# Layer 0 expert-bias term moved from a plain float32 matmul to a stacked hi/lo float32r matmul, with routing weights and biases split and stacked on VectorE and GpSimd

A Trainium2 kernel in raw Bass, reviewed for correctness before it was run.

## The reference

~~~python
import numpy as np
import jax
import jax.numpy as jnp
def _softmax(x, axis=-1):
    return jax.nn.softmax(x, axis=axis)
def _gelu(x):
    return jax.nn.gelu(x, approximate=True)
def _silu(x):
    return jax.nn.silu(x)
def _sigmoid(x):
    return jax.nn.sigmoid(x)
def _layernorm(x, axis=-1, eps=1e-05):
    m = jnp.mean(x, axis=axis, keepdims=True)
    v = jnp.var(x, axis=axis, keepdims=True)
    return (x - m) / jnp.sqrt(v + eps)
def _scatter_add(tgt, idx, src, axis=0):
    return tgt.at[idx].add(src)
def _segment_sum(src, seg, n):
    return jax.ops.segment_sum(src, seg, n)
kernel_name = 'mk_flamingo_gated_d2_seqx_r8_6593bd'
def setup_inputs(seed: int=0):
    np.random.seed(seed)
    _w = jnp.asarray
    def _rec_inputs():
        import jax
        import jax.numpy as jnp
        _rk = jax.random.key(seed)
        x = -0.000125 + 0.9999 * jax.random.normal(jax.random.fold_in(_rk, 1), (8, 128, 256), jnp.float32)
        _lenS = 128 - jax.random.randint(jax.random.fold_in(_rk, 7), (8,), 0, max(1, 128 // 4) + 1, jnp.int32)
        _lenS2 = 128 - jax.random.randint(jax.random.fold_in(_rk, 8), (8,), 0, max(1, 128 // 4) + 1, jnp.int32)
        _ctx_2048P = jax.random.normal(jax.random.fold_in(_rk, 11), (8, 16, 256), jnp.float32)
        _ctx_2048c = jax.random.dirichlet(jax.random.fold_in(_rk, 511), 0.3 * jnp.ones((16,), jnp.float32), (8, 128))
        _ctx_2048t = jnp.einsum('bsk,bkd->bsd', _ctx_2048c, _ctx_2048P)
        _ctx_2048t = _ctx_2048t * jax.lax.rsqrt(jnp.mean(jnp.square(_ctx_2048t)) + 1e-12) * 0.953939
        ctx_2048 = -0.000514642 + 1.00011 * (_ctx_2048t + 0.3 * jax.random.normal(jax.random.fold_in(_rk, 611), (8, 128, 256), jnp.float32))
        _validS = jnp.arange(128)[None, :] < _lenS[:, None]
        _validS2 = jnp.arange(128)[None, :] < _lenS2[:, None]
        _causal = jnp.tril(jnp.ones((128, 128), dtype=bool))
        mask_BxS2_bk0 = jnp.logical_not(jnp.broadcast_to(_validS2[:, :], (8, 128)))
        _g = jax.random.normal(jax.random.fold_in(_rk, 9001), (2, 2), jnp.float32)
        _g = jnp.sign(_g) * jnp.maximum(jnp.abs(_g), 1.0) + (_g == 0) * 1.0
        g_xattn = _g[0]
        g_ffn = _g[1]
        return (x, ctx_2048, mask_BxS2_bk0, g_xattn, g_ffn)
    x, ctx_2048, mask_BxS2_bk0, g_xattn, g_ffn = _rec_inputs()
    def _L0_xattn_setup():
        import jax, jax.numpy as jnp
        import numpy as np
        key = jax.random.key(seed)
        k1, k2, k3 = jax.random.split(key, 3)
        B, S, D, M = (8, 256, 256, 128)
        hidden_states = jax.random.normal(k1, (B, S, D), dtype=jnp.float32)
        memory_tokens = jax.random.normal(k2, (B, M, D), dtype=jnp.float32)
        memory_mask = jax.random.randint(k3, (B, M), 0, 2).astype(jnp.bool_)
        return {'hidden_states': hidden_states, 'memory_tokens': memory_tokens, 'memory_mask': memory_mask}
    _L0_xattn_all = _L0_xattn_setup()
    _L0_xattn_in = {k: v for k, v in _L0_xattn_all.items() if k in ()}
    del _L0_xattn_all
    def _L0_ffn_setup():
        import jax, jax.numpy as jnp
        import numpy as np
        B, S, D, F, E, K = (2, 256, 256, 1024, 8, 2)
        key = jax.random.key(seed)
        k0, k1, k2, k3 = jax.random.split(key, 4)
        scale = lambda k, shape, fan_in: jax.random.normal(k, shape, jnp.float32) * fan_in ** (-0.5)
        return {'inputs': jax.random.normal(k0, (B, S, D), jnp.float32), 'gate_w': scale(k1, (D, E), D), 'gate_b': jnp.zeros((E,), jnp.float32), 'w1': scale(k2, (E, D, F), D), 'b1': jnp.zeros((E, F), jnp.float32), 'w2': scale(k3, (E, F, D), F), 'b2': jnp.zeros((E, D), jnp.float32)}
    _L0_ffn_all = _L0_ffn_setup()
    _L0_ffn_in = {k: v for k, v in _L0_ffn_all.items() if k in ('gate_w', 'gate_b', 'w1', 'b1', 'w2', 'b2')}
    del _L0_ffn_all
    def _L1_xattn_setup():
        import jax, jax.numpy as jnp
        import numpy as np
        from math import sqrt
        key = jax.random.key(seed)
        kq, kk, kv = jax.random.split(key, 3)
        B, D, N = (8, 128, 256)
        Q = jax.random.normal(kq, (B, D, N), dtype=jnp.float32)
        K = jax.random.normal(kk, (B, D, N), dtype=jnp.float32)
        V = jax.random.normal(kv, (B, D, N), dtype=jnp.float32)
        return {'Q': Q, 'K': K, 'V': V}
    _L1_xattn_all = _L1_xattn_setup()
    _L1_xattn_in = {k: v for k, v in _L1_xattn_all.items() if k in ()}
    del _L1_xattn_all
    def _L1_ffn_setup():
        import jax, jax.numpy as jnp
        import numpy as np
        B, S, H = (2, 64, 256)
        E, I, K = (64, 176, 6)
        NS = 2
        SH_I = I * NS
        key = jax.random.key(seed)
        ks = jax.random.split(key, 6)
        s = 0.02
        return {'hidden_states': jax.random.normal(ks[0], (B, S, H), jnp.float32), 'gate_w': jax.random.normal(ks[1], (E, H), jnp.float32) * s, 'experts_w1': jax.random.normal(ks[2], (E, I, H), jnp.float32) * s, 'experts_w2': jax.random.normal(ks[3], (E, H, I), jnp.float32) * s, 'shared_gate_up': jax.random.normal(ks[4], (2 * SH_I, H), jnp.float32) * s, 'shared_down': jax.random.normal(ks[5], (H, SH_I), jnp.float32) * s}
    _L1_ffn_all = _L1_ffn_setup()
    _L1_ffn_in = {k: v for k, v in _L1_ffn_all.items() if k in ('gate_w', 'experts_w1', 'experts_w2', 'shared_gate_up', 'shared_down')}
    del _L1_ffn_all
    return {'x': x, 'ctx_2048': ctx_2048, 'mask_BxS2_bk0': mask_BxS2_bk0, 'g_xattn': g_xattn, 'g_ffn': g_ffn, 'L0_ffn_gate_w': _L0_ffn_in['gate_w'], 'L0_ffn_gate_b': _L0_ffn_in['gate_b'], 'L0_ffn_w1': _L0_ffn_in['w1'], 'L0_ffn_b1': _L0_ffn_in['b1'], 'L0_ffn_w2': _L0_ffn_in['w2'], 'L0_ffn_b2': _L0_ffn_in['b2'], 'L1_ffn_gate_w': _L1_ffn_in['gate_w'], 'L1_ffn_experts_w1': _L1_ffn_in['experts_w1'], 'L1_ffn_experts_w2': _L1_ffn_in['experts_w2'], 'L1_ffn_shared_gate_up': _L1_ffn_in['shared_gate_up'], 'L1_ffn_shared_down': _L1_ffn_in['shared_down']}
def reference(x, ctx_2048, mask_BxS2_bk0, g_xattn, g_ffn, L0_ffn_gate_w, L0_ffn_gate_b, L0_ffn_w1, L0_ffn_b1, L0_ffn_w2, L0_ffn_b2, L1_ffn_gate_w, L1_ffn_experts_w1, L1_ffn_experts_w2, L1_ffn_shared_gate_up, L1_ffn_shared_down):
    import jax
    import jax.numpy as jnp
    def _L0_xattn_ref(hidden_states, memory_tokens, memory_mask):
        import jax, jax.numpy as jnp
        import numpy as np
        B, S, D = hidden_states.shape
        scale = 1.0 / jnp.sqrt(jnp.asarray(D, hidden_states.dtype))
        scores = jnp.einsum('bsd,bmd->bsm', hidden_states, memory_tokens) * scale
        neg_inf = jnp.asarray(-1e+30, scores.dtype)
        scores = jnp.where(memory_mask[:, None, :], scores, neg_inf)
        attn = jax.nn.softmax(scores, axis=-1)
        readout = jnp.einsum('bsm,bmd->bsd', attn, memory_tokens)
        valid_b = jnp.any(memory_mask, axis=-1)
        out = jnp.where(valid_b[:, None, None], readout, jnp.zeros_like(readout))
        return out
    def _L0_ffn_ref(inputs, gate_w, gate_b, w1, b1, w2, b2):
        import jax, jax.numpy as jnp
        import numpy as np
        B, S, D, F, E, K = (2, 256, 256, 1024, 8, 2)
        x = inputs.reshape(-1, inputs.shape[-1])
        n = x.shape[0]
        gate_probs = jax.nn.softmax(x @ gate_w + gate_b, axis=-1)
        weights, selected = jax.lax.top_k(gate_probs, K)
        weights = weights / jnp.sum(weights, axis=-1, keepdims=True)
        comb = jnp.zeros((n, E), x.dtype).at[jnp.arange(n)[:, None], selected].set(weights)
        h = jax.nn.gelu(jnp.einsum('nd,edf->enf', x, w1) + b1[:, None, :])
        expert_out = jnp.einsum('enf,efd->end', h, w2) + b2[:, None, :]
        out = jnp.einsum('ne,end->nd', comb, expert_out)
        return out.reshape(inputs.shape[:-1] + (out.shape[-1],))
    def _L1_xattn_ref(Q, K, V):
        import jax, jax.numpy as jnp
        import numpy as np
        from math import sqrt
        dk = Q.shape[1]
        x = jnp.einsum('bdn,bdm->bnm', Q, K) / sqrt(dk)
        score = jax.nn.sigmoid(x)
        out = jnp.einsum('bvn,bnm->bvm', V, score)
        return out
    def _L1_ffn_ref(hidden_states, gate_w, experts_w1, experts_w2, shared_gate_up, shared_down):
        import jax, jax.numpy as jnp
        import numpy as np
        B, S, H = (2, 64, 256)
        E, I, K = (64, 176, 6)
        NS = 2
        SH_I = I * NS
        orig_shape = hidden_states.shape
        x = hidden_states.reshape(-1, orig_shape[-1])
        router_logits = x @ gate_w.T
        probs = jax.nn.softmax(router_logits, axis=-1)
        topk_w, topk_idx = jax.lax.top_k(probs, K)
        topk_w = topk_w / jnp.sum(topk_w, axis=-1, keepdims=True)
        combine = jnp.sum(jax.nn.one_hot(topk_idx, E, dtype=x.dtype) * topk_w[..., None], axis=1)
        h = jax.nn.silu(jnp.einsum('th,eih->tei', x, experts_w1))
        y = jnp.einsum('tei,ehi->teh', h, experts_w2)
        routed_out = jnp.einsum('teh,te->th', y, combine)
        gu = x @ shared_gate_up.T
        g, u = jnp.split(gu, 2, axis=-1)
        shared_out = jax.nn.silu(g) * u @ shared_down.T
        return (routed_out + shared_out).reshape(orig_shape)
    x = x + jnp.tanh(g_xattn[0]) * _L0_xattn_ref(_layernorm(x, axis=-1), ctx_2048, mask_BxS2_bk0)
    x = x + jnp.tanh(g_ffn[0]) * _L0_ffn_ref(_layernorm(x, axis=-1), L0_ffn_gate_w, L0_ffn_gate_b, L0_ffn_w1, L0_ffn_b1, L0_ffn_w2, L0_ffn_b2)
    x = x + jnp.tanh(g_xattn[1]) * _L1_xattn_ref(_layernorm(x, axis=-1), ctx_2048, ctx_2048)
    x = x + jnp.tanh(g_ffn[1]) * _L1_ffn_ref(_layernorm(x, axis=-1), L1_ffn_gate_w, L1_ffn_experts_w1, L1_ffn_experts_w2, L1_ffn_shared_gate_up, L1_ffn_shared_down)
    return x
_drawn_inputs = setup_inputs
def setup_inputs(seed=0):
    import zlib
    import numpy as np
    out = dict(_drawn_inputs(seed))
    spreads = {'g_ffn': (-1.0, 0.6),
     'L0_ffn_gate_b': (0.0, 0.71),
     'L0_ffn_b1': (0.0, 0.8),
     'L0_ffn_b2': (0.0, 0.684)}
    factors = {'L1_ffn_gate_w': 8.0,
     'L1_ffn_experts_w1': 8.0,
     'L1_ffn_experts_w2': 8.0,
     'L1_ffn_shared_gate_up': 8.0,
     'L1_ffn_shared_down': 8.0}
    for name, (base, spread) in spreads.items():
        noise = np.random.default_rng([zlib.crc32(name.encode()), seed]).standard_normal(out[name].shape)
        drawn = base * np.exp(spread * noise) if base else spread * noise
        out[name] = jnp.asarray(drawn.astype(out[name].dtype))
    for name, factor in factors.items():
        out[name] = (out[name] * factor).astype(out[name].dtype)
    return out
~~~

## The kernel before

This version passed the check below.

Parts that the change does not touch are left out, as marked.

~~~python
import concourse.bass as bass
from concourse import mybir
from contextlib import ExitStack
F32 = mybir.dt.float32
F32R = mybir.dt.float32r
U8 = mybir.dt.uint8
ALU = mybir.AluOpType
ACT = mybir.ActivationFunctionType
AX_X = mybir.AxisListType.X
P = 128
B, S, D = 8, 128, 256
KD = D // P
TOK = B * S
HALF = TOK // 2
PAIRS = B // 2
E0, F0, TOP0 = 8, 1024, 2
E1, I1, TOP1, SH1 = 64, 176, 6, 352
EPS = 1e-5
NEG = -1e30
ROUNDS = 8
CH0 = F0 // P
EPR0 = E0 // ROUNDS
EPR1 = E1 // ROUNDS
CH1 = EPR1 * I1 // P
SHC = -(-SH1 // P)
SLOTS = CH1
CSLOTS = 4
SPAN0 = CH0 // 2
UNIT = (2, 2, 1, 1)
DVE_FROM = (4, 6, 8, 8)
GROUPS_BEFORE = tuple(sum(B // u for u in UNIT[:n]) for n in range(4))
WARM = (12, 6, 8)
AHEAD = 2
STEPS0, STEPSH, STEPS1 = 2 * CH0 * ROUNDS, 2 * SHC, 2 * CH1 * ROUNDS
BASE_SH = STEPS0
BASE1 = STEPS0 + STEPSH
LAST = STEPS0 + STEPSH + STEPS1
WB_SH = CH0 * ROUNDS
WB1 = WB_SH + 2 * SHC
CREDIT = 2
def loads_before(layer, slot):
    if layer == 0:
        return 0
    return (ROUNDS if slot < CH0 else 0) + (1 if slot < 2 * SHC else 0)
def pieces(t):
# ... lines 46 to 54 left out
def flamingo_kernel(nc, x, ctx, ctx_t, mask, g_xattn, g_ffn, gate0, gate0_b, w0, b1, b2,
                    gate1, w1, w_shared, out):
    comb_rows = nc.dram_tensor("comb_rows", (2, E1, TOK), F32).ap()
    with ExitStack() as stack:
        def sb(name, shape, dt=F32):
            return stack.enter_context(nc.sbuf_tensor(name, shape, dt))
        def sem(name):
            return stack.enter_context(nc.semaphore(name))
# ... lines 63 to 69 left out
        mask_sb = sb("mask_sb", [P, B, S], U8)
        ident = sb("ident", [P, P])
        gains = sb("gains", [P, 4])
        tanh_g = sb("tanh_g", [P, 4])
        valid = sb("valid", [P, B])
        row_max = sb("row_max", [P, B])
        neg_max = sb("neg_max", [P, B])
        row_sum = sb("row_sum", [P, B])
        row_inv = sb("row_inv", [P, B])
        row_gain = sb("row_gain", [P, B])
        stats = sb("stats", [P, B, 6])
        mean_var = sb("mean_var", [P, B, 2])
        rstd = sb("rstd", [P, B])
        shift_n = sb("shift_n", [P, B])
        gate_sb = [sb("gate0_sb", [P, KD, E0]), sb("gate1_sb", [P, KD, E1])]
        gate_b_sb = sb("gate_b_sb", [E0, 1])
        b1_sb = sb("b1_sb", [P, WB_SH])
        b1_round = sb("b1_round", [P, CH0])
        b2_sb = sb("b2_sb", [E0, D])
        stage = sb("stage", [P, SLOTS, 2 * D])
        w_hi = sb("w_hi", [P, SLOTS, 2 * D], F32R)
        w_lo = sb("w_lo", [P, SLOTS, 2 * D], F32R)
        hid_hi = sb("hid_hi", [P, 2, HALF], F32R)
        hid_lo = sb("hid_lo", [P, 2, HALF], F32R)
        y_t = sb("y_t", [P, KD, TOK])
        masked = y_t[:, 0, :].rearrange("p (b s) -> p b s", b=B)
        probs = y_t[:, 1, :].rearrange("p (b s) -> p b s", b=B)
        shared_act = y_t[:, 0, :].rearrange("p (h t) -> p h t", h=2)
        shared_hid = y_t[:, 1, :].rearrange("p (h t) -> p h t", h=2)
        probs_t = sb("probs_t", [P, B, S])
        score1 = sb("score1", [P, 2, 2 * D])
        logit = sb("logit", [P, B * E1])
        expo = sb("expo", [P, B * E1])
        pext = [sb("pext0", [P, B, E0 + 8 - TOP0]), sb("pext1", [P, B, E1 + 8 - TOP1])]
        prep = [sb("prep0", [P, B, E0 + 8 - TOP0]), sb("prep1", [P, B, E1 + 8 - TOP1])]
        top8 = sb("top8", [P, B, 8])
        comb = sb("comb", [P, B, E1])
# ... lines 107 to 112 left out
        ps_h = [stack.enter_context(nc.psum_tensor(f"ps_h{i}", [P, HALF], F32)) for i in range(2)]
        ps_a = [stack.enter_context(nc.psum_tensor(f"ps_a{i}", [P, HALF], F32)) for i in range(2)]
        ps_o = [stack.enter_context(nc.psum_tensor(f"ps_o{i}", [P, HALF], F32)) for i in range(4)]
# ... lines 116 to 124 left out
        gains_ready, moments_ready, rstd_ready, scale_ready, xn_ready, xn_ready_dve = (
            sem(n) for n in ("gains_ready", "moments_ready", "rstd_ready", "scale_ready", "xn_ready", "xn_ready_dve"))
        xn_turned, xt_hi_ready = sem("xn_turned"), sem("xt_hi_ready")
        xn_t_ready_act, xn_t_ready_dve = sem("xn_t_ready_act"), sem("xn_t_ready_dve")
        xt_lo_ready = [sem("xt_lo_dve_ready"), sem("xt_lo_pool_ready")]
        score0_ready, max_ready, probs_ready, probs_turned, probs_t_ready, read0_ready = (
            sem(n) for n in ("score0_ready", "max_ready", "probs_ready", "probs_turned", "probs_t_ready", "read0_ready"))
        score1_done, score1_ready, read1_ready = (sem(n) for n in ("score1_done", "score1_ready", "read1_ready"))
        logits_done, shifted_ready, expo_ready, comb_ready, comb_turned, comb_t_ready, comb_out = (
            sem(n) for n in ("logits_done", "shifted_ready", "expo_ready", "comb_ready", "comb_turned", "comb_t_ready", "comb_out"))
        w_in = [sem(f"w_in{t}") for t in range(SLOTS)]
        w_split = sem("w_split")
        comb_in = [sem(f"comb_in{c}") for c in range(CSLOTS)]
        up_done, linear_done, act_done, mult_done, hi_done, lo_done, down_done = (
            sem(n) for n in ("up_done", "linear_done", "act_done", "mult_done", "hi_done", "lo_done", "down_done"))
        y_ready_act, y_ready_dve, y_turned, out_ready, stored = (
            sem(n) for n in ("y_ready_act", "y_ready_dve", "y_turned", "out_ready", "stored"))
        split_hi, bias_ready = sem("split_hi"), sem("bias_ready")
        gated, logit_t_ready = sem("gated"), sem("logit_t_ready")
        first_turned, first_spread_dve, first_spread_act = (
            sem(n) for n in ("first_turned", "first_spread_dve", "first_spread_act"))
        def wait_normed(engine, n, b):
            if b >= DVE_FROM[n]:
                engine.wait_ge(xn_ready_dve, sum(B - f for f in DVE_FROM[:n]) + b - DVE_FROM[n] + 1)
            else:
                engine.wait_ge(xn_ready, sum(DVE_FROM[:n]) + b + 1)
        def wait_turned(engine, n, q):
            if n == 0 or q < PAIRS // 2:
                engine.wait_ge(xn_t_ready_act, (0, PAIRS, PAIRS + PAIRS // 2)[n] + q + 1)
            else:
                engine.wait_ge(xn_t_ready_dve, PAIRS // 2 * (n - 2) + q + 1)
        block = stack.enter_context(nc.Block())
        @block.sync
        def _(sp):
            for q in range(PAIRS):
                sp.dma_start(xs[:, 2 * q:2 * q + 2, :], x[2 * q:2 * q + 2].rearrange("b s d -> s b d")).then_inc(x_in[q], 16)
            for q in range(PAIRS):
                sp.dma_start(ctx_tsb[:, 2 * q:2 * q + 2], ctx_t[:, 2 * q:2 * q + 2]).then_inc(ctx_t_in[q], 16)
            sp.dma_start(ctx_sb[:], ctx.rearrange("b s d -> s b d")).then_inc(ctx_in, 16)
            for dst, src in ((gate_sb[0][:], gate0), (gate_sb[1][:], gate1), (gate_b_sb[:], gate0_b.unsqueeze(1)),
                             (b1_sb[:], b1), (b2_sb[:], b2)):
                sp.dma_start(dst, src).then_inc(small_in, 16)
            def load_weights(block, t, split_no):
                if split_no is not None:
                    sp.wait_ge(w_split, split_no)
                sp.dma_start(stage[:, t, :], block).then_inc(w_in[t], 16)
            def spread0(i, part, steps_done):
                if steps_done is not None:
                    sp.wait_ge(mult_done, steps_done)
                sp.dma_start(comb_b[:, part, :], comb_rows[0, i].partition_broadcast(P)).then_inc(comb_in[part], 16)
            def spread1(i, t, steps_done):
                if steps_done is not None:
                    sp.wait_ge(mult_done, steps_done)
                for expert, first, end in pieces(t):
                    sp.dma_start(comb_b[first:end, t % CSLOTS, :],
                                 comb_rows1[i, expert].partition_broadcast(end - first)).then_inc(comb_in[t % CSLOTS], 16)
            def round0(i, first, last):
                for t in range(CH0):
                    if t % SPAN0 == 0 and not (first and t == 0):
# ... lines 184 to 189 left out
                    else:
                        load_weights(w1_v[0, t], t, i * CH0 + (t + 1))
            def round1(i, first, last):
                for t in range(CH1):
                    if t >= CSLOTS:
                        free = i * (2 * CH1) + (BASE1 + 2 * (t - CSLOTS + 1) + CREDIT)
                    elif first:
                        free = STEPS0 + CREDIT
                    else:
                        before = max(u for u in range(CH1) if u % CSLOTS == t)
                        free = (i - 1) * (2 * CH1) + (BASE1 + 2 * (before + 1) + CREDIT)
                    if not (first and t == 0):
                        spread1(i, t, free)
                    if not last:
                        load_weights(w1_v[i + 1, t], t, i * CH1 + (WB1 + t + 1))
            def send_comb(layer):
                experts = (E0, E1)[layer]
                sp.wait_ge(comb_t_ready, 2 * (layer + 1))
                sp.dma_start(comb_rows[layer, 0:experts, :], comb_t[0:experts, :]).then_inc(comb_out, 16)
                sp.wait_ge(comb_out, 16 * (layer + 1))
            w0_v = w0.rearrange("(i t) p n -> i t p n", t=CH0)
            w1_v = w1.rearrange("(i t) p n -> i t p n", t=CH1)
            comb_rows1 = comb_rows[1].rearrange("(i e) t -> i e t", e=EPR1)
            for t in range(CH0):
                load_weights(w0_v[0, t], t, None)
            for t in range(CH0, CH1):
                load_weights(w1_v[0, t], t, None)
            send_comb(0)
            round0(0, True, False)
            with sp.Fori(1, ROUNDS - 1) as i:
                round0(i, False, False)
            round0(ROUNDS - 1, False, True)
            for t in range(2 * SHC):
                load_weights(w1_v[0, t], t, WB_SH + t + 1)
# ... lines 224 to 228 left out
            for q in range(PAIRS):
                sp.wait_ge(out_ready, q + 1)
                sp.dma_start(out[2 * q:2 * q + 2].rearrange("b s d -> s b d"), xs[:, 2 * q:2 * q + 2, :]).then_inc(stored, 16)
            sp.wait_ge(stored, 16 * PAIRS)
        @block.gpsimd
        def _(pool):
            pool.memset(zero[:], 0.0).then_inc(const_ready, 1)
            pool.memset(ident[:], 0.0).then_inc(const_ready, 1)
            pool.memset(minus_half[:], -0.5).then_inc(const_ready, 1)
            pool.wait_ge(const_ready, 3)
            pool.affine_select(out=ident[:], in_=ident[:], compare_op=ALU.not_equal, fill=1.0, base=0,
                               pattern=[[-1, P]], channel_multiplier=1).then_inc(const_ready, 1)
            pool.memset(scratch[:, 0:1], 0.0).then_inc(act_done, CREDIT)
            pool.memset(scratch[:, 1:2], 0.0).then_inc(mult_done, CREDIT)
            pool.memset(scratch[:, 2:3], 0.0).then_inc(down_done, CREDIT)
            pool.memset(scratch[:, 3:4], 0.0).then_inc(lo_done, CREDIT)
            def split(t, loads, block_no, free_after):
                pool.wait_ge(w_in[t], 16 * loads)
                if free_after is not None:
                    pool.wait_ge(down_done, free_after)
                pool.tensor_tensor(w_hi[:, t, :], stage[:, t, :], zero[:].broadcast_to([P, 2 * D]), ALU.add).then_inc(split_hi, 1)
                pool.wait_ge(split_hi, block_no + 1)
                pool.tensor_tensor(w_lo[:, t, :], stage[:, t, :], w_hi[:, t, :].bitcast(F32), ALU.subtract
                                   ).then_inc(w_split, 1)
            def after_step(step):
                return step + 1 + CREDIT
            def lower_norm(n, q):
                pool.wait_ge(xt_hi_ready, PAIRS * n + q + 1)
                cols = slice(q * 2 * S, (q + 1) * 2 * S)
                pool.tensor_tensor(xt_lo[:, :, cols], xn_t[:, :, cols], xt_hi[:, :, cols].bitcast(F32),
                                   ALU.subtract).then_inc(xt_lo_ready[1], 1)
            def scales(n, q):
                part = slice(UNIT[n] * q, UNIT[n] * (q + 1))
                pool.wait_ge(moments_ready, GROUPS_BEFORE[n] + q + 1)
                pool.tensor_tensor(rstd[:, part], mean_var[:, part, 1], minus_half[:, 0:UNIT[n]], ALU.pow
                                   ).then_inc(rstd_ready, 1)
                pool.wait_ge(rstd_ready, GROUPS_BEFORE[n] + q + 1)
                pool.tensor_tensor(shift_n[:, part], mean_var[:, part, 0], rstd[:, part], ALU.mult
                                   ).then_inc(scale_ready, 1)
            for q in range(PAIRS):
                scales(0, q)
            for t in range(AHEAD):
                split(t, 1, t, None)
            for q in range(PAIRS):
                scales(1, q)
            for q in range(PAIRS // 2, PAIRS):
                lower_norm(0, q)
            for t in range(AHEAD, CH0):
                split(t, 1, t, None)
            with pool.Fori(1, ROUNDS) as i:
                for t in range(CH0):
                    split(t, i + 1, i * CH0 + t, (i - 1) * (2 * CH0) + after_step(2 * t + 1))
            for j in range(2 * SHC):
                split(j, ROUNDS + 1, WB_SH + j, after_step(2 * ((ROUNDS - 1) * CH0 + j) + 1))
            for n in (2, 3):
                for q in range(B // UNIT[n]):
                    scales(n, q)
            for q in range(PAIRS // 2, PAIRS):
                lower_norm(1, q)
            for t in range(CH1):
                if t < 2 * SHC:
                    free = after_step(BASE_SH + 2 * (t % SHC) + 1)
# ... lines 291 to 300 left out
        def _(pe):
            def keep_warm(times, bank):
                for _ in range(times):
                    nc.tensor.matmul(bank[:, 0:P], ident[:], ident[:], start=True, stop=True)
# ... lines 305 to 331 left out
            def round_steps(layer, i, last, begun=0):
# ... lines 333 to 336 left out
                for s in range(steps):
# ... lines 338 to 340 left out
                    if s >= begun and not (last and wrap):
                        up_step(half, t, i * steps + (base + ahead), i * chunks + (wbase + ahead // 2))
                    pe.wait_ge(lo_done, i * steps + (base + s + 1 + CREDIT))
                    down(s // 2, half, begun > 0 and s < 2, last and s >= steps - 2)
            def rounds(layer, first):
                with pe.Fori(first, ROUNDS - 1) as i:
                    round_steps(layer, i, False)
# ... lines 348 to 372 left out
            def gate1_pair(q):
                wait_turned(pe, 2, q)
                for b in (2 * q, 2 * q + 1):
                    for k in range(KD):
                        m = nc.tensor.matmul(ps_o[0][:, b * E1:(b + 1) * E1], xn_t[:, k, b * S:(b + 1) * S],
                                             gate_sb[1][:, k, :], start=(k == 0), stop=(k == KD - 1))
                if q == PAIRS - 1:
                    m.then_inc(logits_done, 1)
            def score0(q):
                pe.wait_ge(ctx_t_in[q], 16)
                wait_turned(pe, 0, q)
                for b in (2 * q, 2 * q + 1):
                    for k in range(KD):
                        m = nc.tensor.matmul(ps_o[q][:, (b % 2) * S:(b % 2 + 1) * S], xn_t[:, k, b * S:(b + 1) * S],
                                             ctx_tsb[:, b, k, :], start=(k == 0), stop=(k == KD - 1))
                m.then_inc(score0_ready, 1)
            def turn_first(layer, half, bank):
                pe.wait_ge(comb_ready, layer + 1)
                for b in range(4 * half, 4 * half + 4):
                    m = nc.tensor.matmul(bank[:, (b % 4) * S:(b % 4 + 1) * S], comb[:, b, 0:1].broadcast_to([P, P]),
                                         ident[:], start=True, stop=True)
                m.then_inc(first_turned, 1)
            def turn_comb(layer, banks):
                experts = (E0, E1)[layer]
                pe.wait_ge(comb_ready, layer + 1)
                for b in range(B):
                    m = nc.tensor.transpose(banks[b // 4][0:experts, (b % 4) * S:(b % 4 + 1) * S],
                                            comb[:, b, 0:experts], ident[:])
                m.then_inc(comb_turned, 1)
            def read1(b):
                pe.wait_ge(score1_ready, b + 1)
                if 2 <= b < 6:
                    wait_normed(pe, 2, 2 * (b - 2) + 1)
                elif b >= 6:
                    wait_normed(pe, 3, b - 6)
                for k in range(KD):
                    m = nc.tensor.matmul(ps_r[b][:, 0:D], ctx_tsb[:, b, k, :],
                                         score1[:, b % 2, k * D:(k + 1) * D], start=(k == 0), stop=(k == KD - 1))
                m.then_inc(read1_ready, 1)
            def turn_output(layer):
# ... lines 413 to 428 left out
            turn_norm(0, 3)
            turn_probs(0)
            score0(2)
            pe.wait_ge(ctx_in, 16)
            read0(0)
            turn_probs(1)
            score0(3)
            read0(1)
            turn_probs(2)
            read0(2)
            turn_probs(3)
            read0(3)
            pe.wait_ge(small_in, 16 * 5)
            keep_warm(WARM[1], ps_o[0])
            turn_norm(1, 0)
            for q in range(1, PAIRS):
                turn_norm(1, q)
                gate0_pair(q - 1)
            gate0_pair(PAIRS - 1)
            turn_logits()
            for half in range(2):
                pe.wait_ge(xt_lo_ready[half], 2)
                up_step(half, 0, half, 0)
            up_step(0, 1, 2, 1)
            turn_first(0, 0, ps_o[0])
            turn_comb(0, (ps_o[1], ps_o[3]))
            turn_first(0, 1, ps_o[2])
            up_step(1, 1, 3, 1)
            pe.wait_ge(first_spread_dve, 1)
            pe.wait_ge(first_spread_act, 1)
            pe.wait_ge(comb_t_ready, 2)
            round_steps(0, 0, False, begun=2)
            for d in range(KD):
                for half in range(2):
                    nc.tensor.matmul(ps_o[2 * d + half][:], b2_sb[:, d * P:(d + 1) * P],
                                     comb_t[0:E0, half * HALF:(half + 1) * HALF], start=False, stop=False)
            rounds(0, 1)
            turn_output(0)
            keep_warm(WARM[2], ps_o[2])
            for b in range(B):
                wait_normed(pe, 2, b)
                if b >= 2:
                    pe.wait_ge(score1_ready, b - 1)
                for k in range(KD):
                    m = nc.tensor.matmul(ps_o[b % 2][:, k * D:(k + 1) * D], xn[:, b, k * P:(k + 1) * P],
                                         ctx_sb[:, b, :], start=True, stop=True)
                m.then_inc(score1_done, 1)
                if b >= 1:
# ... lines 477 to 521 left out
        def _(act):
            def norm(n, q):
                act.wait_ge(scale_ready, GROUPS_BEFORE[n] + q + 1)
                for b in range(UNIT[n] * q, UNIT[n] * (q + 1)):
                    nc.scalar.activation(xn[:, b, :], xs[:, b, :], ACT.Identity, bias=shift_n[:, b:b + 1],
                                         scale=rstd[:, b:b + 1]).then_inc(xn_ready, 1)
            def take_turned(n, q):
                act.wait_ge(xn_turned, PAIRS * n + q + 1)
                nc.scalar.activation(xn_t[:, :, q * 2 * S:(q + 1) * 2 * S],
                                     ps_t[q][:].rearrange("p (k t) -> p k t", k=KD), ACT.Copy).then_inc(xn_t_ready_act, 1)
            def upper_norm(n, q):
                wait_turned(act, n, q)
                nc.scalar.activation(xt_hi[:, :, q * 2 * S:(q + 1) * 2 * S],
                                     xn_t[:, :, q * 2 * S:(q + 1) * 2 * S], ACT.Copy).then_inc(xt_hi_ready, 1)
            def take_logits(half):
                act.wait_ge(gated, half + 1)
                nc.scalar.activation(logit_t[:, half * HALF:(half + 1) * HALF], ps_o[half][0:E0, :], ACT.Identity,
                                     bias=gate_b_sb[:]).then_inc(logit_t_ready, 1)
            def spread_first(layer, bank):
                act.wait_ge(first_turned, 2 * layer + 2)
                nc.scalar.activation(comb_b[:, 0, HALF:TOK], bank[:], ACT.Copy).then_inc(first_spread_act, 1)
            def exponent(layer):
                act.wait_ge(shifted_ready, layer + 1)
                n = B * (E0, E1)[layer]
                nc.scalar.activation(expo[:, 0:n], logit[:, 0:n], ACT.Exp).then_inc(expo_ready, 1)
            def take_comb(layer, banks):
                experts = (E0, E1)[layer]
                act.wait_ge(comb_turned, layer + 1)
                for g in range(2):
                    nc.scalar.activation(comb_t[0:experts, g * HALF:(g + 1) * HALF], banks[g][0:experts, :], ACT.Copy
                                         ).then_inc(comb_t_ready, 1)
            def upper_half(half, step_no, hidden):
                act.wait_ge(mult_done, step_no + 1 + CREDIT)
                act.wait_ge(down_done, step_no + 1)
                nc.scalar.activation(hid_hi[:, half, :], hidden, ACT.Copy).then_inc(hi_done, 1)
            def activate(half, step_no, func, bias):
                act.wait_ge(up_done, step_no + 1)
                act.wait_ge(lo_done, step_no + 1)
                nc.scalar.activation(ps_a[half][:], ps_h[half][:], func, bias=bias).then_inc(act_done, 1)
            def step(half, step_no, func, bias):
                activate(half, step_no, func, bias)
                upper_half(half, step_no, ps_a[half][:])
            def shared_step(half, step_no, banks):
                act.wait_ge(up_done, step_no + 1)
                act.wait_ge(lo_done, step_no + 1)
                nc.scalar.activation(shared_act[:, half, :], banks[0][:], ACT.Silu).then_inc(act_done, 1)
                upper_half(half, step_no, shared_hid[:, half, :])
            def outputs(layer):
                for half in range(2):
                    act.wait_ge(down_done, (STEPS0, LAST)[layer] - 1 + half + CREDIT)
                    nc.scalar.activation(y_t[:, 0, half * HALF:(half + 1) * HALF], ps_o[half][:], ACT.Copy,
                                         scale=tanh_g[:, 2 + layer:3 + layer]).then_inc(y_ready_act, 1)
            act.dma_start(mask_sb[:], mask.partition_broadcast(P)).then_inc(mask_in, 16)
            act.dma_start(gains[:, 0:2], g_xattn.partition_broadcast(P)).then_inc(gains_in, 16)
            act.dma_start(gains[:, 2:4], g_ffn.partition_broadcast(P)).then_inc(gains_in, 16)
            nc.scalar.preload_act_table(ACT.Exp)
            def exponents0(q):
                act.wait_ge(max_ready, q + 1)
                for b in (2 * q, 2 * q + 1):
                    nc.scalar.activation(probs[:, b, :], masked[:, b, :], ACT.Exp, bias=neg_max[:, b:b + 1],
                                         scale=float(D) ** -0.5, accum_out=row_sum[:, b:b + 1]).then_inc(probs_ready, 1)
            def take_probs(q):
                act.wait_ge(probs_turned, q + 1)
                nc.scalar.activation(probs_t[:, 2 * q:2 * q + 2, :].rearrange("p b s -> p (b s)"), ps_o[q][:, 0:2 * S],
                                     ACT.Copy).then_inc(probs_t_ready, 1)
            norm(0, 0)
            norm(0, 1)
            take_turned(0, 0)
            take_turned(0, 1)
            act.wait_ge(gains_in, 32)
            nc.scalar.activation(tanh_g[:], gains[:], ACT.Tanh).then_inc(gains_ready, 1)
            take_turned(0, 2)
# ... lines 594 to 597 left out
            take_probs(1)
            exponents0(2)
            take_probs(2)
            exponents0(3)
            take_probs(3)
            norm(1, 0)
            take_turned(1, 0)
            norm(1, 1)
            take_turned(1, 1)
            norm(1, 2)
            upper_norm(1, 0)
            upper_norm(1, 1)
            act.wait_ge(small_in, 16 * 5)
            take_logits(0)
            upper_norm(1, 2)
            upper_norm(1, 3)
            take_logits(1)
            exponent(0)
            nc.scalar.preload_act_table(ACT.Gelu_apprx_tanh)
            nc.scalar.activation(b1_round[:], b1_sb[:, 0:CH0], ACT.Copy).then_inc(bias_ready, 1)
            act.wait_ge(bias_ready, 1)
            for s in range(2):
                activate(s % 2, s, ACT.Gelu_apprx_tanh, b1_round[:, s // 2:s // 2 + 1])
            take_comb(0, (ps_o[1], ps_o[3]))
            upper_half(0, 0, ps_a[0][:])
            spread_first(0, ps_o[2])
            upper_half(1, 1, ps_a[1][:])
            for s in range(2, 2 * CH0):
                step(s % 2, s, ACT.Gelu_apprx_tanh, b1_round[:, s // 2:s // 2 + 1])
            with act.Fori(1, ROUNDS) as i:
                nc.scalar.activation(b1_round[:], b1_sb[:, bass.ds(i * CH0, CH0)], ACT.Copy).then_inc(bias_ready, 1)
                act.wait_ge(bias_ready, i + 1)
                for s in range(2 * CH0):
                    step(s % 2, i * (2 * CH0) + s, ACT.Gelu_apprx_tanh, b1_round[:, s // 2:s // 2 + 1])
            nc.scalar.preload_act_table(ACT.Sigmoid)
            outputs(0)
            def weigh(b):
                act.wait_ge(score1_done, b + 1)
                if b >= 2:
                    act.wait_ge(read1_ready, b - 1)
                nc.scalar.activation(score1[:, b % 2, :], ps_o[b % 2][:], ACT.Sigmoid, scale=float(S) ** -0.5
                                     ).then_inc(score1_ready, 1)
# ... lines 640 to 675 left out
            take_comb(1, ps_a)
            act.wait_ge(comb_t_ready, 4)
            with act.Fori(0, ROUNDS) as i:
                for s in range(2 * CH1):
# ... lines 680 to 682 left out
        def _(dve):
            count, gain_no = [0], [0]
            def link(ins):
                count[0] += 1
                ins.then_inc(vec, 1)
                dve.wait_ge(vec, count[0])
            def mark(ins):
                count[0] += 1
                ins.then_inc(vec, 1)
                return count[0]
            def layernorm(n, new_rows, lag):
# ... lines 694 to 697 left out
                def statistics(q):
                    if rows[q] is not None:
                        dve.wait_ge(vec, rows[q])
                    for b in range(unit * q, unit * (q + 1)):
                        m = nc.vector.bn_stats(stats[:, b, :], xs[:, b, :])
# ... lines 703 to 724 left out
                else:
                    for q in range(groups):
# ... lines 727 to 729 left out
                        moments(q)
            def over(v, n):
                return v.unsqueeze(2).broadcast_to([P, B, n])
            def routed(v, layer):
                return v[:, 0:B * (E0, E1)[layer]].rearrange("p (b e) -> p b e", b=B)
            def take_turned(n):
                for q in range(PAIRS // 2, PAIRS):
# ... lines 737 to 742 left out
                    nc.vector.tensor_tensor(xt_lo[:, :, cols], xn_t[:, :, cols], xt_hi[:, :, cols].bitcast(F32),
                                            ALU.subtract).then_inc(xt_lo_ready[0], 1)
            def shift(layer, bank):
                experts = (E0, E1)[layer]
                lg, raw = routed(logit, layer), routed(bank, layer)
                dve.wait_ge(logits_done, layer + 1)
                link(nc.vector.tensor_reduce(row_max[:], raw, AX_X, ALU.max))
                nc.vector.tensor_tensor(lg, raw, over(row_max[:], experts), ALU.subtract).then_inc(shifted_ready, 1)
            def probabilities(layer):
                experts = (E0, E1)[layer]
# ... lines 753 to 757 left out
            def largest(layer):
                experts, top = ((E0, TOP0), (E1, TOP1))[layer]
                for b in range(B):
                    m = nc.vector.max(top8[:, b, :], pext[layer][:, b, 0:experts])
                link(m)
                link(nc.vector.memset(top8[:, :, top:8], -1.0))
            def take_out(layer):
                for b in range(B):
                    m = nc.vector.match_replace(prep[layer][:, b, :], top8[:, b, :], pext[layer][:, b, :], 0.0)
                link(m)
            def spread_first(layer, bank):
                dve.wait_ge(first_turned, 2 * layer + 1)
                nc.vector.tensor_copy(comb_b[:, 0, 0:HALF], bank[:]).then_inc(first_spread_dve, 1)
            def combine(layer):
                experts, top = ((E0, TOP0), (E1, TOP1))[layer]
                ex = routed(expo, layer)
                link(nc.vector.tensor_reduce(row_sum[:], top8[:, :, 0:top], AX_X, ALU.add))
                link(nc.vector.reciprocal(row_inv[:], row_sum[:]))
                link(nc.vector.tensor_tensor(ex, pext[layer][:, :, 0:experts], prep[layer][:, :, 0:experts], ALU.subtract))
                nc.vector.tensor_tensor(comb[:, :, 0:experts], ex, over(row_inv[:], experts), ALU.mult
                                        ).then_inc(comb_ready, 1)
            def lower(half, step_no, hidden):
                dve.wait_ge(hi_done, step_no + 1)
                nc.vector.tensor_tensor(hid_lo[:, half, :], hidden, hid_hi[:, half, :].bitcast(F32),
                                        ALU.subtract).then_inc(lo_done, 1)
            def step(half, step_no, slot, loads):
                dve.wait_ge(act_done, step_no + 1 + CREDIT)
                if loads is not None:
                    dve.wait_ge(comb_in[slot], loads)
                nc.vector.tensor_tensor(ps_a[half][:], ps_a[half][:], comb_b[:, slot, half * HALF:(half + 1) * HALF],
                                        ALU.mult).then_inc(mult_done, 1)
                lower(half, step_no, ps_a[half][:])
            def shared_step(half, step_no, linear_no, banks):
                dve.wait_ge(act_done, step_no + 1 + CREDIT)
                dve.wait_ge(linear_done, linear_no + 1)
                nc.vector.tensor_tensor(shared_hid[:, half, :], banks[1][:], shared_act[:, half, :], ALU.mult
                                        ).then_inc(mult_done, 1)
                lower(half, step_no, shared_hid[:, half, :])
            def outputs(layer):
                for half in range(2):
                    dve.wait_ge(down_done, (STEPS0, LAST)[layer] - 1 + half + CREDIT)
                    nc.vector.tensor_scalar(y_t[:, 1, half * HALF:(half + 1) * HALF], ps_o[2 + half][:],
                                            tanh_g[:, 2 + layer:3 + layer], None, ALU.mult).then_inc(y_ready_dve, 1)
            def loaded(q):
                dve.wait_ge(x_in[q], 16)
                return None
            def add_read0(q):
                def gain(p, ins):
                    part = slice(2 * p, 2 * p + 2)
                    if ins == 0:
# ... lines 808 to 843 left out
            def norm(n, q):
                dve.wait_ge(rstd_ready, GROUPS_BEFORE[n] + q + 1)
                for b in (2 * q, 2 * q + 1):
                    nc.vector.tensor_scalar(xn[:, b, :], xs[:, b, :], mean_var[:, b, 0:1], rstd[:, b:b + 1],
                                            ALU.add, ALU.mult).then_inc(xn_ready_dve, 1)
            def mask_scores(q):
                part = slice(2 * q, 2 * q + 2)
# ... lines 851 to 912 left out
def kernel(**inputs):
# ... lines 914 to 916 left out
    a = {k: np.ascontiguousarray(v) for k, v in inputs.items()}
    def up_layout(rows):
        return rows.reshape(-1, P, KD, P).transpose(0, 3, 2, 1).reshape(-1, P, D)
    def padded(rows):
        return np.concatenate([rows, np.zeros((SHC * P - rows.shape[0], rows.shape[1]), rows.dtype)])
    gu = a["L1_ffn_shared_gate_up"]
# ... lines 923 to 944 left out
    for name, v in arrays.items():
        arrays[name] = v = np.ascontiguousarray(v)
        args[name] = nc.dram_tensor(f"in_{name}", v.shape, mybir.dt.from_np(v.dtype), kind="ExternalInput").ap()
    out = nc.dram_tensor("out_x", (B, S, D), F32, kind="ExternalOutput").ap()
# ... lines 949 to 952 left out
~~~

## The change

The layer 0 bias term, routing weights times `b2`, was a K=8 float32 matmul on the tensor engine. The change makes it one K=24 float32r matmul per output bank by stacking three products along the contraction: hi·hi, hi·lo and lo·hi. VectorE writes the weights as column groups hi, hi, lo and full into `comb`, so the existing transpose also produces the stack. GpSimd builds the matching `b2_stack` from three loaded copies of `b2` with row masks, and rounds the transposed weights into `comb_stack`.

~~~diff
--- before.py
+++ after.py
@@ -29,8 +29,10 @@
 UNIT = (2, 2, 1, 1)
 DVE_FROM = (4, 6, 8, 8)
 GROUPS_BEFORE = tuple(sum(B // u for u in UNIT[:n]) for n in range(4))
 WARM = (12, 6, 8)
+COMB_COL = (3 * E0, 0)
+SMALL = 7
 AHEAD = 2
 STEPS0, STEPSH, STEPS1 = 2 * CH0 * ROUNDS, 2 * SHC, 2 * CH1 * ROUNDS
 BASE_SH = STEPS0
 BASE1 = STEPS0 + STEPSH
@@ -84,9 +86,18 @@
         gate_sb = [sb("gate0_sb", [P, KD, E0]), sb("gate1_sb", [P, KD, E1])]
         gate_b_sb = sb("gate_b_sb", [E0, 1])
         b1_sb = sb("b1_sb", [P, WB_SH])
         b1_round = sb("b1_round", [P, CH0])
-        b2_sb = sb("b2_sb", [E0, D])
+        b2_sb = sb("b2_sb", [3 * E0, D])
+        b2_hi = sb("b2_hi", [3 * E0, D], F32R)
+        b2_lo = sb("b2_lo", [3 * E0, D], F32R)
+        b2_up = sb("b2_up", [3 * E0, D])
+        b2_low = sb("b2_low", [3 * E0, D])
+        b2_stack = sb("b2_stack", [3 * E0, D], F32R)
+        comb_stack = sb("comb_stack", [3 * E0, TOK], F32R)
+        comb_hi = sb("comb_hi", [P, B, E0], F32R)
+        middle = sb("middle", [3 * E0, 1])
+        outer = sb("outer", [3 * E0, 1])
         stage = sb("stage", [P, SLOTS, 2 * D])
         w_hi = sb("w_hi", [P, SLOTS, 2 * D], F32R)
         w_lo = sb("w_lo", [P, SLOTS, 2 * D], F32R)
         hid_hi = sb("hid_hi", [P, 2, HALF], F32R)
@@ -138,8 +149,9 @@
         up_done, linear_done, act_done, mult_done, hi_done, lo_done, down_done = (
             sem(n) for n in ("up_done", "linear_done", "act_done", "mult_done", "hi_done", "lo_done", "down_done"))
         y_ready_act, y_ready_dve, y_turned, out_ready, stored = (
             sem(n) for n in ("y_ready_act", "y_ready_dve", "y_turned", "out_ready", "stored"))
+        comb_split, b2_split, stacks_ready = (sem(n) for n in ("comb_split", "b2_split", "stacks_ready"))
         split_hi, bias_ready = sem("split_hi"), sem("bias_ready")
         gated, logit_t_ready = sem("gated"), sem("logit_t_ready")
         first_turned, first_spread_dve, first_spread_act = (
             sem(n) for n in ("first_turned", "first_spread_dve", "first_spread_act"))
@@ -161,9 +173,9 @@
             for q in range(PAIRS):
                 sp.dma_start(ctx_tsb[:, 2 * q:2 * q + 2], ctx_t[:, 2 * q:2 * q + 2]).then_inc(ctx_t_in[q], 16)
             sp.dma_start(ctx_sb[:], ctx.rearrange("b s d -> s b d")).then_inc(ctx_in, 16)
             for dst, src in ((gate_sb[0][:], gate0), (gate_sb[1][:], gate1), (gate_b_sb[:], gate0_b.unsqueeze(1)),
-                             (b1_sb[:], b1), (b2_sb[:], b2)):
+                             (b1_sb[:], b1), *((b2_sb[j * E0:(j + 1) * E0, :], b2) for j in range(3))):
                 sp.dma_start(dst, src).then_inc(small_in, 16)
             def load_weights(block, t, split_no):
                 if split_no is not None:
                     sp.wait_ge(w_split, split_no)
@@ -204,9 +216,10 @@
                         load_weights(w1_v[i + 1, t], t, i * CH1 + (WB1 + t + 1))
             def send_comb(layer):
                 experts = (E0, E1)[layer]
                 sp.wait_ge(comb_t_ready, 2 * (layer + 1))
-                sp.dma_start(comb_rows[layer, 0:experts, :], comb_t[0:experts, :]).then_inc(comb_out, 16)
+                first = COMB_COL[layer]
+                sp.dma_start(comb_rows[layer, 0:experts, :], comb_t[first:first + experts, :]).then_inc(comb_out, 16)
                 sp.wait_ge(comb_out, 16 * (layer + 1))
             w0_v = w0.rearrange("(i t) p n -> i t p n", t=CH0)
             w1_v = w1.rearrange("(i t) p n -> i t p n", t=CH1)
             comb_rows1 = comb_rows[1].rearrange("(i e) t -> i e t", e=EPR1)
@@ -249,8 +262,29 @@
                 pool.tensor_tensor(w_hi[:, t, :], stage[:, t, :], zero[:].broadcast_to([P, 2 * D]), ALU.add).then_inc(split_hi, 1)
                 pool.wait_ge(split_hi, block_no + 1)
                 pool.tensor_tensor(w_lo[:, t, :], stage[:, t, :], w_hi[:, t, :].bitcast(F32), ALU.subtract
                                    ).then_inc(w_split, 1)
+            def stack_biases():
+                def then(ins, steps):
+                    ins.then_inc(b2_split, 1)
+                    pool.wait_ge(b2_split, steps)
+                rows = [3 * E0, D]
+                pool.wait_ge(small_in, 16 * SMALL)
+                then(pool.memset(middle[:], 1.0), 1)
+                then(pool.affine_select(out=middle[:], in_=middle[:], compare_op=ALU.is_ge, fill=0.0, base=-E0,
+                                        pattern=[[0, 1]], channel_multiplier=1), 2)
+                then(pool.affine_select(out=middle[:], in_=middle[:], compare_op=ALU.is_ge, fill=0.0,
+                                        base=2 * E0 - 1, pattern=[[0, 1]], channel_multiplier=-1), 3)
+                then(pool.memset(outer[:], 1.0), 4)
+                then(pool.tensor_tensor(outer[:], outer[:], middle[:], ALU.subtract), 5)
+                then(pool.tensor_tensor(b2_hi[:], b2_sb[:], zero[0:3 * E0].broadcast_to(rows), ALU.add), 6)
+                then(pool.tensor_tensor(b2_lo[:], b2_sb[:], b2_hi[:].bitcast(F32), ALU.subtract), 7)
+                then(pool.tensor_tensor(b2_up[:], b2_hi[:].bitcast(F32), outer[:].broadcast_to(rows), ALU.mult), 8)
+                then(pool.tensor_tensor(b2_low[:], b2_lo[:].bitcast(F32), middle[:].broadcast_to(rows), ALU.mult), 9)
+                pool.tensor_tensor(b2_stack[:], b2_up[:], b2_low[:], ALU.add).then_inc(stacks_ready, 1)
+                pool.wait_ge(comb_t_ready, 2)
+                pool.tensor_tensor(comb_stack[:], comb_t[0:3 * E0, :], zero[0:3 * E0].broadcast_to([3 * E0, TOK]),
+                                   ALU.add).then_inc(stacks_ready, 1)
             def after_step(step):
                 return step + 1 + CREDIT
             def lower_norm(n, q):
                 pool.wait_ge(xt_hi_ready, PAIRS * n + q + 1)
@@ -274,8 +308,9 @@
             for q in range(PAIRS // 2, PAIRS):
                 lower_norm(0, q)
             for t in range(AHEAD, CH0):
                 split(t, 1, t, None)
+            stack_biases()
             with pool.Fori(1, ROUNDS) as i:
                 for t in range(CH0):
                     split(t, i + 1, i * CH0 + t, (i - 1) * (2 * CH0) + after_step(2 * t + 1))
             for j in range(2 * SHC):
@@ -388,17 +423,19 @@
                 m.then_inc(score0_ready, 1)
             def turn_first(layer, half, bank):
                 pe.wait_ge(comb_ready, layer + 1)
                 for b in range(4 * half, 4 * half + 4):
-                    m = nc.tensor.matmul(bank[:, (b % 4) * S:(b % 4 + 1) * S], comb[:, b, 0:1].broadcast_to([P, P]),
+                    m = nc.tensor.matmul(bank[:, (b % 4) * S:(b % 4 + 1) * S], comb[:, b, COMB_COL[layer]:COMB_COL[layer] + 1].broadcast_to([P, P]),
                                          ident[:], start=True, stop=True)
                 m.then_inc(first_turned, 1)
             def turn_comb(layer, banks):
-                experts = (E0, E1)[layer]
+                rows = (4 * E0, E1)[layer]
                 pe.wait_ge(comb_ready, layer + 1)
+                if layer == 0:
+                    pe.wait_ge(comb_split, 3)
                 for b in range(B):
-                    m = nc.tensor.transpose(banks[b // 4][0:experts, (b % 4) * S:(b % 4 + 1) * S],
-                                            comb[:, b, 0:experts], ident[:])
+                    m = nc.tensor.transpose(banks[b // 4][0:rows, (b % 4) * S:(b % 4 + 1) * S],
+                                            comb[:, b, 0:rows], ident[:])
                 m.then_inc(comb_turned, 1)
             def read1(b):
                 pe.wait_ge(score1_ready, b + 1)
                 if 2 <= b < 6:
@@ -437,9 +474,9 @@
             turn_probs(2)
             read0(2)
             turn_probs(3)
             read0(3)
-            pe.wait_ge(small_in, 16 * 5)
+            pe.wait_ge(small_in, 16 * SMALL)
             keep_warm(WARM[1], ps_o[0])
             turn_norm(1, 0)
             for q in range(1, PAIRS):
                 turn_norm(1, q)
@@ -457,12 +494,13 @@
             pe.wait_ge(first_spread_dve, 1)
             pe.wait_ge(first_spread_act, 1)
             pe.wait_ge(comb_t_ready, 2)
             round_steps(0, 0, False, begun=2)
+            pe.wait_ge(stacks_ready, 2)
             for d in range(KD):
                 for half in range(2):
-                    nc.tensor.matmul(ps_o[2 * d + half][:], b2_sb[:, d * P:(d + 1) * P],
-                                     comb_t[0:E0, half * HALF:(half + 1) * HALF], start=False, stop=False)
+                    nc.tensor.matmul(ps_o[2 * d + half][:], b2_stack[:, d * P:(d + 1) * P],
+                                     comb_stack[:, half * HALF:(half + 1) * HALF], start=False, stop=False)
             rounds(0, 1)
             turn_output(0)
             keep_warm(WARM[2], ps_o[2])
             for b in range(B):
@@ -544,12 +582,12 @@
                 act.wait_ge(shifted_ready, layer + 1)
                 n = B * (E0, E1)[layer]
                 nc.scalar.activation(expo[:, 0:n], logit[:, 0:n], ACT.Exp).then_inc(expo_ready, 1)
             def take_comb(layer, banks):
-                experts = (E0, E1)[layer]
+                rows = (4 * E0, E1)[layer]
                 act.wait_ge(comb_turned, layer + 1)
                 for g in range(2):
-                    nc.scalar.activation(comb_t[0:experts, g * HALF:(g + 1) * HALF], banks[g][0:experts, :], ACT.Copy
+                    nc.scalar.activation(comb_t[0:rows, g * HALF:(g + 1) * HALF], banks[g][0:rows, :], ACT.Copy
                                          ).then_inc(comb_t_ready, 1)
             def upper_half(half, step_no, hidden):
                 act.wait_ge(mult_done, step_no + 1 + CREDIT)
                 act.wait_ge(down_done, step_no + 1)
@@ -606,9 +644,9 @@
             take_turned(1, 1)
             norm(1, 2)
             upper_norm(1, 0)
             upper_norm(1, 1)
-            act.wait_ge(small_in, 16 * 5)
+            act.wait_ge(small_in, 16 * SMALL)
             take_logits(0)
             upper_norm(1, 2)
             upper_norm(1, 3)
             take_logits(1)
@@ -773,10 +811,18 @@
                 ex = routed(expo, layer)
                 link(nc.vector.tensor_reduce(row_sum[:], top8[:, :, 0:top], AX_X, ALU.add))
                 link(nc.vector.reciprocal(row_inv[:], row_sum[:]))
                 link(nc.vector.tensor_tensor(ex, pext[layer][:, :, 0:experts], prep[layer][:, :, 0:experts], ALU.subtract))
-                nc.vector.tensor_tensor(comb[:, :, 0:experts], ex, over(row_inv[:], experts), ALU.mult
-                                        ).then_inc(comb_ready, 1)
+                weights = comb[:, :, COMB_COL[layer]:COMB_COL[layer] + experts]
+                nc.vector.tensor_tensor(weights, ex, over(row_inv[:], experts), ALU.mult).then_inc(comb_ready, 1)
+                if layer == 0:
+                    dve.wait_ge(comb_ready, 1)
+                    link(nc.vector.tensor_copy(comb_hi[:], weights))
+                    for j in range(2):
+                        nc.vector.tensor_copy(comb[:, :, j * E0:(j + 1) * E0], comb_hi[:].bitcast(F32)
+                                              ).then_inc(comb_split, 1)
+                    nc.vector.tensor_tensor(comb[:, :, 2 * E0:3 * E0], weights, comb_hi[:].bitcast(F32), ALU.subtract
+                                            ).then_inc(comb_split, 1)
             def lower(half, step_no, hidden):
                 dve.wait_ge(hi_done, step_no + 1)
                 nc.vector.tensor_tensor(hid_lo[:, half, :], hidden, hid_hi[:, half, :].bitcast(F32),
                                         ALU.subtract).then_inc(lo_done, 1)
~~~

## The check

The check is the build for the chip, then a run in the instruction-level simulator with its race detector on. The run must end, and the outputs must be finite and agree with the reference within bounds. The ways it can end:

A. it passes
B. a data race: two accesses to the same memory (SBUF, PSUM or DRAM) that nothing orders, a PSUM bank conflict among them
C. a semaphore race: a wait that different increments can meet, or an increment or clear that is not ordered with a wait and can change what the wait sees
D. deadlock or hang: instructions wait on each other for ever, whether the build finds the cycle, the simulator stops, or the run times out
E. NaN or inf turns up in an output or on the way
F. wrong values: finite, but they differ from the reference by more than the check allows
G. a read of memory that was never written or still holds another tile's data, or an access out of bounds
H. the build refuses the kernel: no space, an operand or instruction that the hardware rules do not allow, or a check of the builder such as low-precision accumulation
I. the chip stops the program with an error

## The review, before the run

**Stack algebra.** `comb` columns 0-7 and 8-15 hold hi, 16-23 hold lo, and 24-31 hold the full weights (`COMB_COL[0]` = 24). `middle` keeps p-8 >= 0 and then 15-p >= 0, so it is 1 on rows 8-15, and `outer` is its complement. `b2_stack` is therefore hi, lo, hi. The contraction gives hi·hi + hi·lo + lo·hi, which drops only lo·lo. Masking multiplies by 0 or 1 and the final add has one zero operand, so nothing is lost there.

**Full-weight users.** `turn_first` reads `COMB_COL[layer]:COMB_COL[layer] + 1`. `send_comb` sends `comb_t[24:32]`. Layer 1 keeps column 0. All agree.

**Uninitialised reads.** The transpose reads `comb[:, b, 0:32]`. Columns 24-31 are covered by `comb_ready`, and 0-23 by `pe.wait_ge(comb_split, 3)` (two copies plus one subtract). `comb_t[0:32]` is written before Pool reads `[0:24]`. All 24 rows of `b2_sb` are loaded.

**VectorE order.** The write of `weights` is followed by `dve.wait_ge(comb_ready, 1)`. The `comb_hi` copy goes through `link`. The two copies and the subtract write disjoint columns.

**PE reading while VectorE writes.** `turn_first(0, 0)` may read column 24 while VectorE writes columns 0-23. The bytes are disjoint although the strided spans interleave. The passing version already had ACT and VectorE filling interleaved column ranges of `xn_t`, and Pool and VectorE those of `xt_lo`. Strided neighbours are therefore unlikely to be reported.

**Reuse of `comb_t`.** Pool is a new reader, and ACT overwrites the buffer in `take_comb(1, ps_a)`. Pool's read increments `stacks_ready`, PE waits for 2, PE later raises `comb_turned` to 2, and ACT waits for that. The order is closed. Layer 1's write of `comb` sits behind `logits_done` 2, after PE's layer 0 reads.

**Semaphore counts.**
- `small_in`: gate0, gate1, gate_b, b1 and three b2 loads make 7. Both visible waits use `SMALL`, as does the new Pool wait.
- `b2_split`: nine `then` calls, waits 1 to 9 in order, all from Pool.
- `stacks_ready`: two Pool increments, one wait for 2.
- `comb_t_ready`: Pool waits for 2. The increments to 3 and 4 come only after the chain above.

**Deadlock.** Pool now blocks on `comb_t_ready` before the round 1 splits. That value needs `turn_comb` and ACT's `take_comb(0, ...)`. These depend on gating, `combine(0)` and the first up steps, whose blocks Pool splits before `stack_biases()`. PE's lookahead into round 1 and its wait for `stacks_ready` come later. VectorE finishes the split before `spread_first`, so no cycle forms there. The cost is only delay.

**PSUM.** The transpose output grows from 8 to 32 rows, still one quadrant of `ps_o[1]` and `ps_o[3]`, and ACT drains it before `down`. The bias matmul keeps `start=False, stop=False` after round 0 has opened the groups.

**Operand rules.** Both operands are float32r tiles written by arithmetic with float32r output, as `w_hi` and `w_lo` are. N=512 is one bank and M=128. K=24 is new for float32r among the code shown, but nothing shown forbids it.

**Space.** The additions are five 1 KiB tiles, 4 KiB for `comb_stack` and small ones, about 9.3 KiB per partition. With plausible sizes for the hidden buffers the total is near 195 KiB. The Trainium skill's SBUF page gives about 208 KiB usable.

**Numerics.** `comb_stack` rounds hi rows that are already float32r, so they stay exact; only lo rows are rounded again. If VectorE's `tensor_copy` into `comb_hi` did not round, lo would be zero and the bias would lose its low part, which could flip layer 1 routing. A float32r output should be a rounding write, as ACT's copy into `hid_hi` relies on.

**Least trust.** `nc.vector.tensor_copy(comb_hi[:], weights)` for its rounding, then the K=24 float32r matmul at build.

Chances: A 88%, B 3%, C 1%, D 1%, E 1%, F 2%, G 1%, H 3%, I 0%.

Forecast: A.

## The result

The version passed the check.

## Which parts matter

Each of these was run through the same check:

- the change without its part at lines 208 to 278 (from `sp.dma_start(comb_rows[layer, 0:experts, :], comb_t[0:experts, :]).the`) of the kernel before: deadlocked ("DeadlockException: Deadlock detected! / simulate(): machine quiescent with 16 timeline(s) still parked — deadlock: /   core 0 I-1363: parked on DeviceAcquire { device: Engine { engine: PE, component: WAIT_STAGE }, role: OTHER, parts: DeviceParts { mask: 65535, mode: 0 } }")
- the change without its part at lines 441 to 464 (from `pe.wait_ge(small_in, 16 * 5)`) of the kernel before: was refused by the build ("AssertionError: matmul contraction dimension (K) mismatch: lhsT has 24, rhs has 8 /   line 994, in kernel: flamingo_kernel(nc, **args, out=out) /   line 335, in flamingo_kernel: @block.tensor")
- the change without its part at lines 548 to 778 (from `experts = (E0, E1)[layer]`) of the kernel before: read memory that it had not written, or went out of bounds ("RuntimeError: Attempt to read data for sbuf tensor comb (id: 57) accessed memory that's uninitialized")

## Why

The version passed. Three runs with a part left out confirm some of what holds it together; the rest is read from the code.

**Where the full weights live.** `COMB_COL = (3 * E0, 0)` puts the layer 0 weights in columns 24-31 of `comb`. Five places must agree: the write in `combine`, the read in `turn_first`, the rows transposed in `turn_comb`, the rows copied in `take_comb`, and `comb_t[first:first + experts, :]` in `send_comb`. The run without lines 548 to 778 wrote the weights to columns 0-7 again and still raised `comb_ready`. By the code `turn_first` then reads column 24, which nothing wrote; the simulator reported a read of uninitialized memory in `comb`, and the message does not name the column.

**PE reading while VectorE still writes.** `turn_first` can start on `comb_ready` while VectorE still fills columns 0-23. One row of `comb` is 64 floats, so column 24 is bytes 96-99 of each 256, and the later writes cover bytes 0-95. The transpose, which reads all 32 columns, waits with `pe.wait_ge(comb_split, 3)`. A wait for 2 would let it start before the third write, into columns 16-23, is known to be done (not run).

**The stack on GpSimd.** The first nine steps are each followed by a wait through `then(...)`, with waits 1 to 9. The last two writes, `b2_stack` and `comb_stack`, each raise `stacks_ready`, and PE waits for 2, so both are done. The run without lines 208 to 278 had no `stack_biases`. The waiter, `pe.wait_ge(stacks_ready, 2)`, comes after PE's round 0, and nothing raised the semaphore. The run deadlocked with an instruction parked on PE's wait stage; the message does not name the semaphore.

**Where the call stands.** Pool calls `stack_biases()` after the round 0 splits and before `pool.Fori(1, ROUNDS)`. The call waits for `comb_t_ready` 2. Of the weight blocks, the work that PE and ACT do before it uses 0 and 1, already split. PE waits for that value too before `round_steps(0, 0, False, begun=2)`. Moved after the loop, the call would deadlock (not run). Pool's trip i = 2 waits for `down` steps of round 1, and PE issues those only after its wait for `stacks_ready`.

**Loads.** Seven DMAs raise `small_in`, and the waits on PE, ACT and Pool ask for `16 * SMALL`. A wait left at 80 could be met by parts of later loads. The Trainium skill's DMA page warns that an early DMA sharing a semaphore can be counted as landed this way. No run isolates this.

**The matmul.** `b2_sb` now has 24 rows, so the operands must change together. The run without lines 441 to 464 was refused: "lhsT has 24, rhs has 8". The full version shows that the build takes a K=24 float32r matmul. `start=False` adds it to the sums opened in round 0.

**The algebra.** The weight rows are hi, hi, lo. `middle` is 1 on rows 8-15, so the bias rows are hi, lo, hi. Of the four products lo·lo is dropped, and the lo parts are themselves written as float32r.

**Not settled.** No run shows how float32r rounds, nor whether the check would notice a lost lo term or a mask wrong by one row.

## On a chip

The split assumes that writing a float32r tile on VectorE or GpSimd leaves a value the tensor engine multiplies without further loss, and the simulator's rounding need not be the chip's. Nothing shown settles this: no skill page gives the float32r rounding.

## The review in hindsight

The forecast was right. The deciding steps were the count "two Pool increments, one wait for 2", the deadlock trace that placed `stack_biases()` between the round 0 splits and the round loop, and the check that every reader of the full weights moved to column 24. The runs without `stack_biases` and without the new `combine` failed in ways that fit those steps, though the messages name neither the semaphore nor the column.

Two steps were weaker than they needed to be. The review rightly found the bytes of the interleaved accesses to `comb` disjoint, but whether the race detector would report them was argued by analogy: "Strided neighbours are therefore unlikely to be reported". The cited cases are two engines writing, while this is one reading and one writing. The byte ranges, 96-99 against 0-95 of each 256, bear out that the bytes are disjoint, and the pass shows that no race was reported. The space total rested on "plausible sizes" for buffers that are not printed, so it was an estimate.

## What to carry to other kernels

When a buffer's useful columns move, list every reader and writer of the old position and check that each one moved: here one side left behind gave an uninitialised read. When a new producer is added to an engine's stream, count its increments against the consumer's wait, and check that what the producer waits for comes earlier than anything the consumer holds back. When the number of loads on a shared DMA semaphore changes, set every wait for all of those loads to the new full count.
